# A change to a kernel

A Trainium2 kernel in Tile. Each change is traced through the code before it is run; then its result is given, and at the end why.

## The inputs

From the reference program:

~~~python
kernel_name = 'mk_decoder_postln_d1_seqx_r2_33f22c'
~~~

The reference program's inputs, by name, type and shape:

~~~text
x: float32 [8, 100, 512]
ctx_1024: float32 [8, 722, 512]
L0_attn_key: float32 [1024, 4, 512]
L0_attn_value: float32 [1024, 4, 512]
L0_attn_u_w: float32 [1024, 512]
L0_attn_u_b: float32 [1024]
L0_attn_v_w: float32 [1024, 512]
L0_attn_v_b: float32 [1024]
L0_attn_o_w: float32 [512, 1024]
L0_attn_o_b: float32 [512]
L0_attn_pos: float32 [8, 1023]
L0_attn_zero: float32 [8, 1]
L0_attn_neg: float32 [8, 1023]
L0_xattn_Wq: float32 [512, 512]
L0_xattn_bq: float32 [512]
L0_xattn_Wk: float32 [512, 512]
L0_xattn_bk: float32 [512]
L0_xattn_Wv: float32 [512, 512]
L0_xattn_bv: float32 [512]
L0_xattn_Wo: float32 [512, 512]
L0_xattn_bo: float32 [512]
L0_ffn_W1: float32 [8, 2048, 512]
L0_ffn_W2: float32 [8, 512, 2048]
L0_ffn_Wr: float32 [8, 512]
~~~

## The kernel

This version passes the check below. Parts that the changes do not touch are left out, as marked.

~~~python
import math
from contextlib import ExitStack, contextmanager
import concourse.bass as bass
import concourse.tile as tile
from concourse import mybir
from concourse.masks import make_identity
from concourse._compat import with_exitstack
F32 = mybir.dt.float32
BF16 = mybir.dt.bfloat16
I32 = mybir.dt.int32
AF = mybir.ActivationFunctionType
ALU = mybir.AluOpType
AX = mybir.AxisListType
PE = mybir.EngineType.PE
ACT = mybir.EngineType.Activation
DVE = mybir.EngineType.DVE
POOL = mybir.EngineType.Pool
P = 128
NG = 8
LG = 100
T = NG * LG
HT = T // 2
NT = 7
LT = T - (NT - 1) * P
D = 512
DC = D // P
NH = 8
NHX = 16
DH = D // NHX
NE = 8
NQ = 4
NLAG = 2 * NG - 1
MASKED = -1.0e30
CAP = 256
SLOTS = NE * CAP
ST = CAP // P
NF = 16
FAR = 1.0e6
GATE = D
NUM = GATE + NE
RW = 528
@with_exitstack
def decoder_kernel(
    ctx: ExitStack,
    tc: tile.TileContext,
    x: bass.AP,
    ctxt: bass.AP,
    taps: bass.AP,
    uw: bass.AP,
    vw: bass.AP,
    ow: bass.AP,
    ub: bass.AP,
    vb: bass.AP,
    ob: bass.AP,
    wq: bass.AP,
    wk: bass.AP,
    wv: bass.AP,
    wo: bass.AP,
    bq: bass.AP,
    bk: bass.AP,
    bv: bass.AP,
    bo: bass.AP,
    w1: bass.AP,
    w2: bass.AP,
    wr: bass.AP,
    out: bass.AP,
):
    nc = tc.nc
    const = ctx.enter_context(tc.tile_pool(name="const", bufs=1))
    ring = ctx.enter_context(tc.tile_pool(name="ring", bufs=8))
    main = ctx.enter_context(tc.tile_pool(name="main", bufs=1))
    dram = ctx.enter_context(tc.tile_pool(name="dram", bufs=1, space=bass.MemoryType.DRAM))
    psum = {}
    @contextmanager
    def banks(name, ones, twos):
        with tc.tile_pool(name=f"ps1{name}", bufs=ones, space=bass.MemoryType.PSUM) as p1, \
                tc.tile_pool(name=f"ps2{name}", bufs=twos, space=bass.MemoryType.PSUM) as p2:
            psum[1], psum[2] = p1, p2
            yield
    def bank1(name):
        return psum[1].tile([P, D], F32, tag="b1", name=name)
    def bank2(name):
        return psum[2].tile([P, 2, D], F32, tag="b2", name=name)
    def weights(src, name):
        w = ring.tile([P, DC, D], F32, tag="w", name=name)
        nc.sync.dma_start(w, src)
        return w
    def cols(g):
        return slice(g * LG, (g + 1) * LG)
    def half(h):
        return slice(h * HT, (h + 1) * HT)
    def size(t):
        return P if t < NT - 1 else LT
    def toks(t):
        return slice(t * P, t * P + size(t))
    xrows = x.rearrange("g p d -> (g p) d")
    orows = out.rearrange("g p d -> (g p) d")
    idx = main.tile([P, 2, NT], I32, tag="idx", name="idx")
    most = main.tile([1, 1], I32, tag="most", name="most")
    front = ctx.enter_context(ExitStack())
    kvp = front.enter_context(tc.tile_pool(name="kvp", bufs=1))
    ctx_s = kvp.tile([P, DC, T], F32, tag="ctx_s", name="ctx_s")
    wk_s = ring.tile([P, DC, D], F32, tag="w", name="wk_s")
    nc.sync.dma_start(wk_s[:, 0, :], wk[:, 0, :])
    nc.sync.dma_start(ctx_s[:, 0, :], ctxt[:, 0, :])
    nc.sync.dma_start(wk_s[:, 1:, :], wk[:, 1:, :])
    nc.sync.dma_start(ctx_s[:, 1:, :], ctxt[:, 1:, :])
    xs = main.tile([P, NT, RW], F32, tag="xs", name="xs")
    for a, b in ((0, 4), (4, 6)):
        nc.sync.dma_start(
            xs[:, a:b, :D], xrows[a * P : b * P].rearrange("(t p) d -> p t d", p=P)
        )
    nc.sync.dma_start(xs[:LT, NT - 1, :D], xrows[toks(NT - 1)])
    ident = const.tile([P, P], F32, tag="ident", name="ident")
    make_identity(nc, ident)
    def small(shape, src, name, pool=const):
        t = pool.tile(shape, F32, tag=name, name=name)
        nc.gpsimd.dma_start(t, src)
        return t
    bk_s = small([P, DC], bk, "bk_s")
    vb_s = small([P, NH], vb, "vb_s")
# ... lines 122 to 128 left out
    root = const.tile([P, 2, 4], F32, tag="root", name="root")
    nc.vector.memset(root[:, 0, :], 0.5)
    nc.vector.memset(root[:, 1, :], -0.5)
    eps_s = const.tile([P, 1], F32, tag="eps_s", name="eps_s")
    nc.vector.memset(eps_s, 1e-5)
    ones = const.tile([P, P], F32, tag="ones", name="ones")
    nc.vector.memset(ones, 1.0)
    ident_b = const.tile([LG, LG], BF16, tag="ident_b", name="ident_b")
    nc.vector.tensor_copy(ident_b, ident[:LG, :LG])
    mask = const.tile([LG, LG], BF16, tag="mask", name="mask")
    nc.gpsimd.memset(mask, 0.0)
    nc.gpsimd.affine_select(
        out=mask, in_=mask, compare_op=ALU.is_ge, fill=MASKED, base=0,
        pattern=[[-1, LG]], channel_multiplier=1,
    )
    mask4 = mask.unsqueeze(1).to_broadcast([LG, DC, LG])
    low = const.tile([P, NE, NE], F32, tag="low", name="low")
    nc.gpsimd.memset(low, 1.0)
    nc.gpsimd.affine_select(
        out=low, in_=low, compare_op=ALU.is_gt, fill=0.0, base=0,
        pattern=[[1, NE], [-1, NE]], channel_multiplier=0,
    )
    before = const.tile([P, P], F32, tag="before", name="before")
    nc.gpsimd.memset(before, 1.0)
    nc.gpsimd.affine_select(
        out=before, in_=before, compare_op=ALU.is_gt, fill=0.0, base=0,
        pattern=[[1, P]], channel_multiplier=-1,
    )
    first = const.tile([P, NE], F32, tag="first", name="first")
    cum = const.tile([P, NE], F32, tag="cum", name="cum")
    for e in range(NE):
        nc.vector.memset(first[:, e : e + 1], float(e * CAP))
    nc.vector.tensor_scalar_mul(cum, first, 1.0 / P)
    limit = const.tile([P, NE], F32, tag="limit", name="limit")
    nc.vector.tensor_scalar_add(limit, first, float(CAP))
    number = const.tile([P, NT], I32, tag="number", name="number")
    nc.gpsimd.iota(number, pattern=[[P, NT]], base=0, channel_multiplier=1)
    nc.gpsimd.memset(xs[:, :, GATE:], 0.0)
    nc.gpsimd.tensor_copy(xs[:, :, NUM], number)
    xg = dram.tile([SLOTS, RW], F32, tag="xg", name="xg")
    z = dram.tile([T, D], F32, tag="z", name="z")
    empty = kvp.tile([P, RW], F32, tag="empty", name="empty")
    nc.vector.memset(empty, 0.0)
    nc.vector.memset(empty[:, NUM : NUM + 1], FAR)
    def to_columns(src, dst, t, name, copy):
        n = size(t)
        pt = bank1(name).rearrange("p (c t) -> p c t", c=DC)
        for c in range(DC):
            nc.tensor.transpose(pt[:, c, :n], src[:n, c * P : (c + 1) * P], ident[:n, :n])
        copy(dst[:, :, toks(t)], pt[:, :, :n])
    def norm(t, name, work, engine):
        n = size(t)
        row = xs[:n, t, :D]
        st = work.tile([P, 6], F32, tag="st", name=f"st_{name}_{t}")
        nc.vector.bn_stats(st[:n], row)
        mv = work.tile([P, 2], F32, tag="mv", name=f"mv_{name}_{t}")
        nc.vector.bn_aggr(mv[:n], st[:n])
        rs = work.tile([P, 1], F32, tag="rs", name=f"rs_{name}_{t}")
        nc.vector.tensor_scalar_add(rs[:n], mv[:n, 1:2], 1e-5)
        nc.gpsimd.tensor_tensor(rs[:n], rs[:n], root[:n, 1, :1], ALU.pow)
        engine.tensor_scalar(row, row, mv[:n, 0:1], rs[:n], ALU.subtract, ALU.mult)
    with front:
        vx = kvp.tile([LG, NG, D], F32, tag="vx", name="vx")
        kt = kvp.tile([P, DC, T], F32, tag="mid", name="kt")
        with tc.tile_pool(name="work_a", bufs=2) as work, banks("a", 4, 2):
# ... lines 194 to 197 left out
            def key(o, c):
                for t in range(2):
                    nc.tensor.matmul(
                        pk[o][t][:, :HT], wk_s[:, c, o * P : (o + 1) * P], ctx_s[:, c, half(t)],
                        start=(c == 0), stop=(c == DC - 1),
                    )
            xt = main.tile([P, DC, T], F32, tag="xt", name="xt")
            ss = const.tile([P, NT], F32, tag="ss", name="ss")
            nc.vector.memset(ss, 1.0)
            xns = [work.tile([P, D], F32, tag="xn", name=f"xn_{t}", bufs=NT) for t in range(NT)]
            batches = (range(4), range(4, NT))
            def roots(tiles):
                s4 = ss[:, tiles[0] : tiles[-1] + 1]
                nc.vector.tensor_scalar_mul(s4, s4, 1.0 / D)
                nc.gpsimd.tensor_tensor(s4, s4, root[:, 0, : len(tiles)], ALU.pow)
                nc.vector.tensor_scalar_add(s4, s4, 1e-8)
                nc.vector.reciprocal(s4, s4)
            def scaled(tiles):
                for t in tiles:
                    n = size(t)
                    nc.vector.tensor_scalar_mul(xns[t][:n], xs[:n, t, :D], ss[:n, t : t + 1])
            def key_out(o, t, scalar):
                dst, src, bias = kt[:, o, half(t)], pk[o][t][:, :HT], bk_s[:, o : o + 1]
                if scalar:
                    nc.scalar.activation(dst, src, AF.Identity, bias=bias)
                else:
                    nc.vector.tensor_scalar_add(dst, src, bias)
            with tc.manual_schedule(engines={POOL}):
# ... lines 226 to 255 left out
                gt = kvp.tile([P, NH, T], F32, tag="big", name="gt")
# ... lines 257 to 266 left out
                def features(w, b, h, name):
# ... lines 268 to 277 left out
                    f = work.tile([P, T], F32, tag=name, name=f"{name}_{h}")
# ... lines 279 to 282 left out
                for h in range(NH):
                    v = features(vws[h // 4], vb_s, h, "v")
                    u = features(uws[h // 4], ub_s, h, "u")
                    y = work.tile([P, T], F32, tag="y", name=f"y_{h}")
                    def tap(k):
                        i = h * NLAG + k + NG - 1
                        return taps_s[:, i : i + 1]
# ... lines 290 to 312 left out
            x1t = main.tile([P, DC, T], F32, tag="xt", name="x1t")
            def mixed(t):
                n = size(t)
                po = bank1(f"po_{t}")
                for h in range(NH):
                    nc.tensor.matmul(
                        po[:n], gt[:, h, toks(t)], ows[h // 4][:, h % 4, :],
                        start=(h == 0), stop=(h == NH - 1),
                    )
                nc.vector.tensor_tensor(xs[:n, t, :D], po[:n], xs[:n, t, :D], ALU.add)
                norm(t, "a", work, nc.vector)
            def turned(t):
                n = size(t)
                to_columns(xs[:, t, :], x1t, t, f"x1t_{t}", nc.scalar.copy)
                nc.gpsimd.tensor_tensor(xs[:n, t, :D], xs[:n, t, :D], bo_s[:n], ALU.add)
            qa = kvp.tile([P, 2, DC, T], F32, tag="big", name="qa")
            qt, at = qa[:, 0], qa[:, 1]
            def queries(t):
                for o in range(DC):
                    pq = bank1(f"pq_{t}_{o}")
                    for c in range(DC):
                        nc.tensor.matmul(
                            pq[:, :HT], wq_s[:, c, o * P : (o + 1) * P], x1t[:, c, half(t)],
                            start=(c == 0), stop=(c == DC - 1),
                        )
                    nc.scalar.activation(
                        qt[:, o, half(t)], pq[:, :HT], AF.Identity, bias=bq_s[:, o : o + 1]
                    )
# ... lines 341 to 348 left out
        with tc.tile_pool(name="work_b", bufs=2) as work, banks("b", 2, 3):
            scale = 1.0 / math.sqrt(DH)
            def weigh(g, i):
                if i == 0:
                    pr[g] = work.tile([LG, NHX, LG], F32, tag="pr", name=f"pr_{g}", bufs=3)
# ... lines 354 to 366 left out
                top = work.tile([LG, 2, DC], F32, tag="top", name=f"top_{g}_{i}", bufs=3)
# ... lines 368 to 375 left out
                sums = work.tile([LG, 8], F32, tag="sums", name=f"sums_{g}_{i}", bufs=3)
# ... lines 377 to 381 left out
            def turn(g, i):
                if i == 0:
                    prt[g] = work.tile([LG, NHX, LG], F32, tag="prt", name=f"prt_{g}", bufs=2)
                pt = bank2(f"pt_{g}_{i}")
                for k in range(8):
                    nc.tensor.transpose(
                        pt[:LG, k // 4, cols(k % 4)], pr[g][:, 8 * i + k, :], ident[:LG, :LG]
                    )
                nc.scalar.copy(
                    prt[g][:, 8 * i : 8 * i + 8, :].rearrange("p (r c) s -> p r (c s)", r=2),
                    pt[:LG, :, :HT],
                )
            def attend(g):
                av = bank1(f"av_{g}")
                for c in range(DC):
                    for r in range(4):
                        rows = slice(DH * r, DH * (r + 1))
                        nc.tensor.matmul(
                            av[rows, cols(c)],
                            vx[:, g, c * P + DH * r : c * P + DH * (r + 1)],
                            prt[g][:, 4 * r + c, :],
                            start=True, stop=True, skip_group_check=True,
                        )
                nc.scalar.copy(at[:, :, cols(g)], av[:, :HT].rearrange("p (c t) -> p c t", c=DC))
            x2t = main.tile([P, DC, T], F32, tag="xt", name="x2t")
            def project(t, engine):
                n = size(t)
                po = bank1(f"pw_{t}")
                for c in range(DC):
                    nc.tensor.matmul(
                        po[:n], at[:, c, toks(t)], wo_s[:, c, :], start=(c == 0), stop=(c == DC - 1)
                    )
                nc.vector.tensor_tensor(xs[:n, t, :D], po[:n], xs[:n, t, :D], ALU.add)
                norm(t, "b", work, engine)
            sel = work.tile([P, NT, NE], F32, tag="sel", name="sel", bufs=1)
            lgs = {}
            def logits(t, tiles):
                n = size(t)
                to_columns(xs[:, t, :], x2t, t, f"x2t_{t}", nc.scalar.copy)
                nc.scalar.dma_start(z[toks(t), :], xs[:n, t, :D])
                pl = bank1(f"pl_{t}")
                for c in range(DC):
                    nc.tensor.matmul(
                        pl[:n, :NE], x2t[:, c, toks(t)], wr_s[:, c, :], start=(c == 0), stop=(c == DC - 1)
                    )
                if t == tiles[0]:
                    lgs[tiles] = work.tile([P, len(tiles), NE], F32, tag="lg", name=f"lg_{t}")
                    if tiles[-1] == NT - 1:
                        nc.vector.memset(lgs[tiles], 0.0)
                nc.vector.tensor_copy(lgs[tiles][:n, t - tiles[0], :], pl[:n, :NE])
            def route(tiles):
                m, a = len(tiles), tiles[0]
                lg = lgs[tiles]
                name = f"{a}"
                def over_experts(t):
                    return t.unsqueeze(2).to_broadcast([P, m, NE])
                def over_tiles(t, k=m):
                    return t.unsqueeze(1).to_broadcast([t.shape[0], k, NE])
                red = work.tile([P, m], F32, tag="red", name=f"red_{name}")
                ex = work.tile([P, m, NE], F32, tag="ex", name=f"ex_{name}")
                nc.vector.tensor_reduce(red, lg, AX.X, ALU.max)
                nc.vector.tensor_tensor(ex, lg, over_experts(red), ALU.subtract)
                nc.scalar.activation(ex, ex, AF.Exp)
                rk = work.tile([P, m, NE, NE], F32, tag="rk", name=f"rk_{name}", bufs=1)
                tie = work.tile([P, m, NE, NE], F32, tag="tie", name=f"tie_{name}", bufs=1)
                other = lg.unsqueeze(2).to_broadcast([P, m, NE, NE])
                own = lg.unsqueeze(3).to_broadcast([P, m, NE, NE])
                nc.vector.tensor_tensor(tie, other, own, ALU.is_equal)
                nc.vector.tensor_tensor(
                    tie.rearrange("p g e f -> p g (e f)"),
                    tie.rearrange("p g e f -> p g (e f)"),
                    low.rearrange("p e f -> p (e f)").unsqueeze(1).to_broadcast([P, m, NE * NE]),
                    ALU.mult,
                )
                nc.vector.tensor_tensor(rk, other, own, ALU.is_gt)
                nc.vector.tensor_tensor(rk, rk, tie, ALU.add)
                s = sel[:, a : a + m, :]
                nc.vector.tensor_reduce(s, rk, AX.X, ALU.add)
# ... lines 460 to 462 left out
                def count(lhs, rhs, i, j, first_one):
                    nc.tensor.matmul(
                        pc[:, i * NE : j * NE], lhs, rhs, start=first_one, stop=True, skip_group_check=True
                    )
# ... lines 467 to 478 left out
                slot = work.tile([P, m, NE], F32, tag="slot", name=f"slot_{name}")
                lohi = work.tile([P, 2, m], F32, tag="lohi", name=f"lohi_{name}")
                pcs = pc[:, : m * NE].rearrange("p (g e) -> p g e", g=m)
                nc.vector.tensor_tensor(slot, pcs, over_tiles(limit), ALU.is_ge)
                nc.vector.scalar_tensor_tensor(slot, slot, FAR, pcs, ALU.mult, ALU.add)
                nc.vector.tensor_tensor(slot, slot, s, ALU.mult)
                nc.vector.tensor_reduce(lohi[:, 0, :], slot, AX.X, ALU.add)
                nc.vector.tensor_reduce(lohi[:, 1, :], slot, AX.X, ALU.max)
                nc.vector.tensor_tensor(lohi[:, 0, :], lohi[:, 0, :], lohi[:, 1, :], ALU.subtract)
                nc.vector.tensor_copy(idx[:, :, a : a + m], lohi)
                for t in tiles:
                    n = size(t)
                    for k in range(2):
                        i = nc.gpsimd.indirect_dma_start(
                            out=xg,
                            out_offset=bass.IndirectOffsetOnAxis(ap=idx[:n, k, t : t + 1], axis=0),
                            in_=xs[:n, t, :],
                            in_offset=None,
                            bounds_check=SLOTS - 1,
                            oob_is_err=False,
                        )
                        for j in put:
                            tc.declare_no_dep(i.ins, j, reason="no slot is used twice")
                        put.append(i.ins)
                for i in range(whole):
                    nc.vector.tensor_tensor(cum, cum, s[:, i, :], ALU.add)
                if whole < m:
                    pn = bank1("pn")
                    nc.tensor.matmul(pn[:, :NE], ones, cum, start=True, stop=False)
                    nc.tensor.matmul(pn[:, :NE], ones[:LT], s[:LT, whole, :], start=False, stop=True)
                    load = work.tile([1, NE], F32, tag="load", name="load", bufs=1)
                    nc.vector.tensor_tensor(load, pn[:1, :NE], first[:1], ALU.subtract)
                    red1 = work.tile([1, 1], F32, tag="red1", name="red1", bufs=1)
                    nc.vector.tensor_reduce(red1, load, AX.X, ALU.max)
                    nc.vector.tensor_copy(most, red1)
            pr, prt, put = {}, {}, []
            ready = {g: [t for t in range(NT) if min(NG - 1, (t * P + size(t) - 1) // LG) == g] for g in range(NG)}
            first_tiles, next_tiles, last_tiles = (0, 1, 2), (3, 4), (5, 6)
            routed = {t: b for b in (first_tiles, next_tiles, last_tiles) for t in b}
            with tc.manual_schedule(engines={PE}):
                for g in range(2):
                    weigh(g, 0)
                    weigh(g, 1)
                for g in range(NG + 1):
# ... lines 523 to 527 left out
                    if g > 0:
                        for t in ready[g - 1]:
                            project(t, nc.vector if t >= 4 else nc.gpsimd)
                    if g + 2 < NG:
                        weigh(g + 2, 1)
# ... lines 533 to 540 left out
                for t in last_tiles:
                    logits(t, last_tiles)
                route(last_tiles)
    ctx.enter_context(banks("c", 4, 2))
    with ExitStack() as fast:
        work = fast.enter_context(tc.tile_pool(name="work_d", bufs=2))
        ring2 = fast.enter_context(tc.tile_pool(name="ring2", bufs=4))
        rings = [ring] * 8 + [ring2] * 4
        nth = [0]
        def expert_weights(src, name):
            w = rings[nth[0] % len(rings)].tile([P, DC, D], F32, tag="w", name=name)
            nth[0] += 1
            nc.sync.dma_start(w, src)
            return w
        def gather_columns(e):
            rows = work.tile([P, ST, RW], F32, tag="rows", name=f"rows_{e}")
            nc.scalar.dma_start(
                rows, xg[e * CAP : (e + 1) * CAP, :].rearrange("(s p) d -> p s d", p=P)
            )
            xe = work.tile([P, DC, CAP], F32, tag="xe", name=f"xe_{e}")
            for s in range(ST):
                pt = bank1(f"xe_{e}_{s}").rearrange("p (c t) -> p c t", c=DC)
                for c in range(DC):
                    nc.tensor.transpose(pt[:, c, :], rows[:, s, c * P : (c + 1) * P], ident)
                nc.vector.tensor_copy(xe[:, :, s * P : (s + 1) * P], pt)
            gs = work.tile([P, ST], F32, tag="gs", name=f"gs_{e}", bufs=3)
            nc.vector.tensor_copy(gs, rows[:, :, GATE + e])
            to = work.tile([P, ST], I32, tag="to", name=f"to_{e}", bufs=3)
            nc.vector.tensor_copy(to, rows[:, :, NUM])
            return xe, gs, to
        def hidden(e, xe, w):
            ht = work.tile([P, NF, CAP], F32, tag="ht", name=f"ht_{e}")
            for f2 in range(NF // 2):
                ph = bank1(f"ph_{e}_{f2}").rearrange("p (i n) -> p i n", i=2)
                for i in range(2):
                    q, f = divmod(2 * f2 + i, DC)
                    for c in range(DC):
                        nc.tensor.matmul(
                            ph[:, i, :], w[q][:, c, f * P : (f + 1) * P], xe[:, c, :],
                            start=(c == 0), stop=(c == DC - 1),
                        )
                nc.scalar.activation(ht[:, 2 * f2 : 2 * f2 + 2, :], ph, AF.Silu)
            return ht
        def outputs(e, w, ht, gs, to):
            for s in range(ST):
                py = bank1(f"py_{e}_{s}")
                for f in range(NF):
                    nc.tensor.matmul(
                        py, ht[:, f, s * P : (s + 1) * P], w[f // DC][:, f % DC, :],
                        start=(f == 0), stop=(f == NF - 1),
                    )
                ys = work.tile([P, D], F32, tag="ys", name=f"ys_{e}_{s}")
                nc.vector.tensor_scalar_mul(ys, py, gs[:, s : s + 1])
                nc.gpsimd.indirect_dma_start(
                    out=z,
                    out_offset=bass.IndirectOffsetOnAxis(ap=to[:, s : s + 1], axis=0),
                    in_=ys,
                    in_offset=None,
                    bounds_check=T - 1,
                    oob_is_err=False,
                    compute_op=ALU.add,
                )
        pending = None
        for e in range(NE):
            xe, gs, to = gather_columns(e)
            w1_s = [expert_weights(w1[e, q], f"w1_{e}_{q}") for q in range(NQ)]
            w2_s = [expert_weights(w2[e, q], f"w2_{e}_{q}") for q in range(NQ)]
            ht = hidden(e, xe, w1_s)
            if pending is not None:
                outputs(*pending)
            pending = (e, w2_s, ht, gs, to)
        outputs(*pending)
        for t in range(NT):
            n = size(t)
            zl = work.tile([P, D], F32, tag="zl", name=f"zl_{t}", bufs=NT)
            (nc.scalar if t % 2 else nc.sync).dma_start(zl[:n], z[toks(t), :])
            st = work.tile([P, 6], F32, tag="st", name=f"st_d_{t}", bufs=3)
            nc.vector.bn_stats(st[:n], zl[:n])
            mv = work.tile([P, 2], F32, tag="mv", name=f"mv_d_{t}", bufs=3)
            nc.vector.bn_aggr(mv[:n], st[:n])
            rs = work.tile([P, 1], F32, tag="rs", name=f"rs_d_{t}", bufs=3)
            nc.vector.tensor_scalar_add(rs[:n], mv[:n, 1:2], 1e-5)
            nc.gpsimd.tensor_tensor(rs[:n], rs[:n], root[:n, 1, :1], ALU.pow)
            mu = work.tile([P, 1], F32, tag="mu", name=f"mu_d_{t}", bufs=3)
            nc.vector.tensor_scalar(mu[:n], mv[:n, 0:1], rs[:n], -1.0, ALU.mult, ALU.mult)
            nc.scalar.activation(zl[:n], zl[:n], AF.Identity, bias=mu[:n], scale=rs[:n])
            (nc.scalar if t % 2 else nc.sync).dma_start(orows[toks(t), :], zl[:n])
    fullest = nc.values_load(most[:1, :1], min_val=0, max_val=T)
    with tc.If(fullest > CAP), tc.tile_pool(name="work_e", bufs=2) as work:
        acc = work.tile([P, DC, T], F32, tag="acc", name="acc", bufs=1)
        nc.gpsimd.tensor_copy(acc, x2t)
        selc = work.tile([NE, NE, P], F32, tag="sel", name="sel", bufs=1)
        nc.vector.tensor_copy(selc, ident[:NE, :NE].unsqueeze(2).to_broadcast([NE, NE, P]))
        pg = bank2("pg")
        for t in range(NT):
            n = size(t)
            nc.tensor.transpose(
                pg[:NE, t // 4, t % 4 * P : t % 4 * P + n], xs[:n, t, GATE : GATE + NE], ident[:n, :n]
            )
        gtr = work.tile([NE, T], F32, tag="gtr", name="gtr", bufs=1)
        nc.vector.tensor_copy(gtr[:, :D], pg[:NE, 0, :])
        nc.vector.tensor_copy(gtr[:, D:], pg[:NE, 1, : T - D])
        gates = work.tile([P, NE, T], F32, tag="gates", name="gates", bufs=1)
        for e in range(NE):
            pb = bank2(f"pb_{e}")
            for t in range(2):
                nc.tensor.matmul(pb[:, t, :HT], selc[:, e, :], gtr[:, half(t)], start=True, stop=True)
            copy = nc.scalar.copy if e % 2 else nc.vector.tensor_copy
            copy(gates[:, e, :].rearrange("p (t n) -> p t n", t=2), pb[:, :, :HT])
        def hidden(e, q, t, w):
            ht = work.tile([P, DC, HT], F32, tag="ht", name=f"ht_{e}_{q}_{t}", bufs=3)
            for f2 in range(2):
                ph = bank2(f"ph_{e}_{q}_{t}_{f2}")
                for i in range(2):
                    f = 2 * f2 + i
                    for c in range(DC):
                        nc.tensor.matmul(
                            ph[:, i, :HT], w[:, c, f * P : (f + 1) * P], x2t[:, c, half(t)],
                            start=(c == 0), stop=(c == DC - 1),
                        )
                hh = ht[:, 2 * f2 : 2 * f2 + 2, :]
                nc.scalar.activation(hh, ph[:, :, :HT], AF.Silu)
                nc.vector.tensor_tensor(
                    hh, hh, gates[:, e, half(t)].unsqueeze(1).to_broadcast([P, 2, HT]), ALU.mult
                )
            return ht
        def contribute(e, q, t, w, ht):
            for o in range(DC):
                py = bank1(f"py_{e}_{q}_{t}_{o}")
                for f in range(DC):
                    nc.tensor.matmul(
                        py[:, :HT], w[:, f, o * P : (o + 1) * P], ht[:, f, :],
                        start=(f == 0), stop=(f == DC - 1),
                    )
                nc.vector.tensor_tensor(acc[:, o, half(t)], py[:, :HT], acc[:, o, half(t)], ALU.add)
        pending = None
        for e in range(NE):
            for q in range(NQ):
                w1_s = weights(w1[e, q], f"w1_{e}_{q}")
                w2_s = weights(w2[e, q], f"w2_{e}_{q}")
                for t in range(2):
                    ht = hidden(e, q, t, w1_s)
                    if pending is not None:
                        contribute(*pending)
                    pending = (e, q, t, w2_s, ht)
        contribute(*pending)
        for t in range(NT):
            n = size(t)
            pz = bank1(f"pz_{t}")
            for c in range(DC):
                nc.tensor.transpose(pz[:n, c * P : (c + 1) * P], acc[:, c, toks(t)], ident)
            st = work.tile([P, 6], F32, tag="st", name=f"st_c_{t}")
            nc.vector.bn_stats(st[:n], pz[:n])
            mv = work.tile([P, 2], F32, tag="mv", name=f"mv_c_{t}")
            nc.vector.bn_aggr(mv[:n], st[:n])
            rs = work.tile([P, 1], F32, tag="rs", name=f"rs_c_{t}")
            nc.scalar.activation(rs[:n], mv[:n, 1:2], AF.Sqrt, bias=eps_s[:n])
            nc.vector.reciprocal(rs[:n], rs[:n])
            zr = work.tile([P, D], F32, tag="zr", name=f"zr_{t}", bufs=3)
            nc.vector.tensor_scalar(zr[:n], pz[:n], mv[:n, 0:1], rs[:n], ALU.subtract, ALU.mult)
            nc.sync.dma_start(orows[toks(t), :], zr[:n])
def _layout(np, inputs):
    a = {k: np.asarray(v) for k, v in inputs.items()}
    def columns(m):
        return m.reshape(m.shape[0], DC, P).transpose(2, 1, 0)
    def features(w):
        return w.reshape(2, D, DC, P).transpose(0, 3, 2, 1)
    return [
        ("x", a["x"]),
        ("ctxt", columns(a["ctx_1024"][:, :LG].reshape(T, D))),
        ("taps", np.concatenate(
            [a["L0_attn_neg"][:, : NG - 1][:, ::-1], a["L0_attn_zero"], a["L0_attn_pos"][:, : NG - 1]], axis=1
        )),
        ("uw", features(a["L0_attn_u_w"])),
        ("vw", features(a["L0_attn_v_w"])),
        ("ow", a["L0_attn_o_w"].reshape(D, 2, DC, P).transpose(1, 3, 2, 0)),
        ("ub", a["L0_attn_u_b"].reshape(NH, P).T),
        ("vb", a["L0_attn_v_b"].reshape(NH, P).T),
        ("ob", a["L0_attn_o_b"]),
        ("wq", columns(a["L0_xattn_Wq"])),
        ("wk", columns(a["L0_xattn_Wk"])),
        ("wv", columns(a["L0_xattn_Wv"])),
        ("wo", columns(a["L0_xattn_Wo"])),
        ("bq", a["L0_xattn_bq"].reshape(DC, P).T),
        ("bk", a["L0_xattn_bk"].reshape(DC, P).T),
        ("bv", a["L0_xattn_bv"]),
        ("bo", a["L0_xattn_bo"]),
        ("w1", a["L0_ffn_W1"].reshape(NE, NQ, D, DC, P).transpose(0, 1, 4, 3, 2)),
        ("w2", a["L0_ffn_W2"].reshape(NE, D, NQ, DC, P).transpose(0, 2, 4, 3, 1)),
        ("wr", columns(a["L0_ffn_Wr"])),
    ]
def kernel(**inputs):
# ... lines 733 to 739 left out
    for name, value in _layout(_np, inputs):
        value = _np.ascontiguousarray(value)
        arrays[f"in_{name}_dram"] = value
        args.append(
            nc.dram_tensor(
# ... lines 745 to 747 left out
    args.append(nc.dram_tensor("out_0_dram", (NG, LG, D), F32, kind="ExternalOutput").ap())
# ... lines 749 to 753 left out
~~~

## The check

Each version is built for the chip and then run in the instruction-level simulator with its race detector on. The run must end, and the outputs must be finite and agree with the reference within bounds. A version can fail by a data race, a semaphore race, a deadlock, NaN or inf, wrong values, a read of memory that it has not written, or a refusal by the build. The simulator fills memory that was never written with NaN and refuses most reads of bytes that still belong to an earlier tile. Tile gives a tile its slot at its first write; tiles of one tag take their slots in the order in which the code first writes them, while other ready work may be reordered; a deadlock over slots is found when the kernel is built.

## Change 1, to the kernel above

~~~diff
--- before.py
+++ after.py
@@ -35,6 +35,13 @@
 SLOTS = NE * CAP
 ST = CAP // P
 NF = 16
+PLANS = (
+    (240, 240, 240, 240, 208, 192, 160, 128),
+    (208,) * NE,
+    (256, 256, 240, 224, 192, 176, 144, 128),
+    (CAP,) * NE,
+)
+NP = len(PLANS)
 FAR = 1.0e6
 GATE = D
 NUM = GATE + NE
@@ -96,7 +103,9 @@
     xrows = x.rearrange("g p d -> (g p) d")
     orows = out.rearrange("g p d -> (g p) d")
     idx = main.tile([P, 2, NT], I32, tag="idx", name="idx")
-    most = main.tile([1, 1], I32, tag="most", name="most")
+    order = main.tile([1, NE], I32, tag="order", name="order")
+    plan = main.tile([1, 1], I32, tag="plan", name="plan")
+    place = main.tile([P, NE, NE], F32, tag="place", name="place")
     front = ctx.enter_context(ExitStack())
     kvp = front.enter_context(tc.tile_pool(name="kvp", bufs=1))
     ctx_s = kvp.tile([P, DC, T], F32, tag="ctx_s", name="ctx_s")
@@ -159,6 +168,12 @@
     for e in range(NE):
         nc.vector.memset(first[:, e : e + 1], float(e * CAP))
     nc.vector.tensor_scalar_mul(cum, first, 1.0 / P)
+    nums = const.tile([P, NE], F32, tag="nums", name="nums")
+    room = const.tile([1, NP, NE], F32, tag="room", name="room")
+    for e in range(NE):
+        nc.vector.memset(nums[:, e : e + 1], float(e))
+        for p in range(NP):
+            nc.vector.memset(room[:, p, e : e + 1], float(PLANS[p][e]))
     limit = const.tile([P, NE], F32, tag="limit", name="limit")
     nc.vector.tensor_scalar_add(limit, first, float(CAP))
     number = const.tile([P, NT], I32, tag="number", name="number")
@@ -429,6 +444,48 @@
                     if tiles[-1] == NT - 1:
                         nc.vector.memset(lgs[tiles], 0.0)
                 nc.vector.tensor_copy(lgs[tiles][:n, t - tiles[0], :], pl[:n, :NE])
+            def rank_experts(ends):
+                shape = [P, NE, NE]
+                load = work.tile([P, NE], F32, tag="load", name="load", bufs=1)
+                nc.vector.tensor_tensor(load, ends, first, ALU.subtract)
+                other = load.unsqueeze(1).to_broadcast(shape)
+                own = load.unsqueeze(2).to_broadcast(shape)
+                eq = work.tile(shape, F32, tag="eq", name="eq", bufs=1)
+                nc.vector.tensor_tensor(eq, other, own, ALU.is_equal)
+                nc.vector.tensor_tensor(eq, eq, low, ALU.mult)
+                more = work.tile(shape, F32, tag="more", name="more", bufs=1)
+                nc.vector.tensor_tensor(more, other, own, ALU.is_gt)
+                nc.vector.tensor_tensor(more, more, eq, ALU.add)
+                rank = work.tile([P, NE], F32, tag="rank", name="rank", bufs=1)
+                nc.vector.tensor_reduce(rank, more, AX.X, ALU.add)
+                nc.vector.tensor_tensor(
+                    place, rank.unsqueeze(1).to_broadcast(shape),
+                    nums.unsqueeze(2).to_broadcast(shape), ALU.is_equal,
+                )
+                one = [1, NE, NE]
+                pick = work.tile(one, F32, tag="pick", name="pick", bufs=1)
+                nc.vector.tensor_tensor(
+                    pick, place[:1], nums[:1].unsqueeze(1).to_broadcast(one), ALU.mult
+                )
+                red = work.tile([1, NE], F32, tag="kth", name="kth", bufs=1)
+                nc.vector.tensor_reduce(red, pick, AX.X, ALU.add)
+                nc.vector.tensor_copy(order, red)
+                nc.vector.tensor_tensor(
+                    pick, place[:1], load[:1].unsqueeze(1).to_broadcast(one), ALU.mult
+                )
+                sorted_loads = work.tile([1, NE], F32, tag="sorted", name="sorted", bufs=1)
+                nc.vector.tensor_reduce(sorted_loads, pick, AX.X, ALU.add)
+                over = work.tile([1, NP, NE], F32, tag="over", name="over", bufs=1)
+                nc.vector.tensor_tensor(
+                    over, sorted_loads.unsqueeze(1).to_broadcast([1, NP, NE]), room, ALU.is_gt
+                )
+                full = work.tile([1, NP], F32, tag="full", name="full", bufs=1)
+                nc.vector.tensor_reduce(full, over, AX.X, ALU.max)
+                nc.vector.scalar_tensor_tensor(full, full, float(NP), nums[:1, :NP], ALU.mult, ALU.add)
+                nc.vector.tensor_scalar(full, full, float(NP), None, ALU.min)
+                best = work.tile([1, 1], F32, tag="best", name="best", bufs=1)
+                nc.vector.tensor_reduce(best, full, AX.X, ALU.min)
+                nc.vector.tensor_copy(plan, best)
             def route(tiles):
                 m, a = len(tiles), tiles[0]
                 lg = lgs[tiles]
@@ -506,11 +563,7 @@
                     pn = bank1("pn")
                     nc.tensor.matmul(pn[:, :NE], ones, cum, start=True, stop=False)
                     nc.tensor.matmul(pn[:, :NE], ones[:LT], s[:LT, whole, :], start=False, stop=True)
-                    load = work.tile([1, NE], F32, tag="load", name="load", bufs=1)
-                    nc.vector.tensor_tensor(load, pn[:1, :NE], first[:1], ALU.subtract)
-                    red1 = work.tile([1, 1], F32, tag="red1", name="red1", bufs=1)
-                    nc.vector.tensor_reduce(red1, load, AX.X, ALU.max)
-                    nc.vector.tensor_copy(most, red1)
+                    rank_experts(pn[:, :NE])
             pr, prt, put = {}, {}, []
             ready = {g: [t for t in range(NT) if min(NG - 1, (t * P + size(t) - 1) // LG) == g] for g in range(NG)}
             first_tiles, next_tiles, last_tiles = (0, 1, 2), (3, 4), (5, 6)
@@ -541,92 +594,159 @@
                 for t in last_tiles:
                     logits(t, last_tiles)
                 route(last_tiles)
-    ctx.enter_context(banks("c", 4, 2))
-    with ExitStack() as fast:
-        work = fast.enter_context(tc.tile_pool(name="work_d", bufs=2))
-        ring2 = fast.enter_context(tc.tile_pool(name="ring2", bufs=4))
-        rings = [ring] * 8 + [ring2] * 4
-        nth = [0]
-        def expert_weights(src, name):
-            w = rings[nth[0] % len(rings)].tile([P, DC, D], F32, tag="w", name=name)
+    both = (mybir.EngineType.SP, POOL)
+    _, nth_expert = nc.values_load_multi_w_load_instructions(
+        order[:1, :], engines=both, min_val=0, max_val=NE - 1
+    )
+    taken = nc.values_load(plan[:1, :1], min_val=0, max_val=NP)
+    work = ctx.enter_context(tc.tile_pool(name="work_d", bufs=2))
+    ring2 = ctx.enter_context(tc.tile_pool(name="ring2", bufs=4))
+    rings = [ring] * 8 + [ring2] * 4
+    nth = [0]
+    def expert_weights(src, k, name):
+        ws = []
+        for q in range(NQ):
+            w = rings[nth[0] % len(rings)].tile([P, DC, D], F32, tag="w", name=f"{name}_{k}_{q}")
             nth[0] += 1
-            nc.sync.dma_start(w, src)
-            return w
-        def gather_columns(e):
-            rows = work.tile([P, ST, RW], F32, tag="rows", name=f"rows_{e}")
-            nc.scalar.dma_start(
-                rows, xg[e * CAP : (e + 1) * CAP, :].rearrange("(s p) d -> p s d", p=P)
-            )
-            xe = work.tile([P, DC, CAP], F32, tag="xe", name=f"xe_{e}")
-            for s in range(ST):
-                pt = bank1(f"xe_{e}_{s}").rearrange("p (c t) -> p c t", c=DC)
-                for c in range(DC):
-                    nc.tensor.transpose(pt[:, c, :], rows[:, s, c * P : (c + 1) * P], ident)
-                nc.vector.tensor_copy(xe[:, :, s * P : (s + 1) * P], pt)
-            gs = work.tile([P, ST], F32, tag="gs", name=f"gs_{e}", bufs=3)
-            nc.vector.tensor_copy(gs, rows[:, :, GATE + e])
-            to = work.tile([P, ST], I32, tag="to", name=f"to_{e}", bufs=3)
-            nc.vector.tensor_copy(to, rows[:, :, NUM])
-            return xe, gs, to
-        def hidden(e, xe, w):
-            ht = work.tile([P, NF, CAP], F32, tag="ht", name=f"ht_{e}")
+            nc.sync.dma_start(w, src[bass.ds(nth_expert[k], 1), q].rearrange("e p c d -> p (e c) d"))
+            ws.append(w)
+        return ws
+    def fetch(k):
+        rows = work.tile([P, ST, RW], F32, tag="rows", name=f"rows_{k}")
+        nc.gpsimd.dma_start(
+            rows,
+            xg.rearrange("(e s p) d -> e s p d", e=NE, p=P)[bass.ds(nth_expert[k], 1)]
+            .rearrange("e s p d -> p (e s) d"),
+        )
+        g8 = work.tile([P, ST, NE], F32, tag="g8", name=f"g8_{k}")
+        nc.vector.tensor_tensor(
+            g8, rows[:, :, GATE : GATE + NE],
+            place[:, k, :].unsqueeze(1).to_broadcast([P, ST, NE]), ALU.mult,
+        )
+        gs = work.tile([P, ST], F32, tag="gs", name=f"gs_{k}", bufs=4)
+        nc.vector.tensor_reduce(gs, g8, AX.X, ALU.add)
+        to = work.tile([P, ST], I32, tag="to", name=f"to_{k}", bufs=4)
+        nc.vector.tensor_copy(to, rows[:, :, NUM])
+        return rows, gs, to
+    def expert_columns(k, rows, ps):
+        xe = work.tile([P, DC, CAP], F32, tag="xe", name=f"xe_{k}")
+        for s in range(ST):
+            pt = ps.tile([P, DC, P], F32, tag="ph", name=f"xe_{k}_{s}")
+            for c in range(DC):
+                nc.tensor.transpose(pt[:, c, :], rows[:, s, c * P : (c + 1) * P], ident)
+            nc.vector.tensor_copy(xe[:, :, s * P : (s + 1) * P], pt)
+        return xe
+    fetched = {k: fetch(k) for k in range(2)}
+    firsts, seconds = {0: expert_weights(w1, 0, "w1")}, {0: expert_weights(w2, 0, "w2")}
+    firsts[1] = expert_weights(w1, 1, "w1")
+    with tc.tile_pool(name="ps_x", bufs=2, space=bass.MemoryType.PSUM) as ps, \
+            tc.manual_schedule(engines={PE}):
+        xes = {k: expert_columns(k, fetched[k][0], ps) for k in range(2)}
+    def sparse(widths):
+        inner = ExitStack()
+        ps = inner.enter_context(tc.tile_pool(name="ps_d", bufs=4, space=bass.MemoryType.PSUM))
+        tmp = inner.enter_context(tc.tile_pool(name="work_f", bufs=2))
+        def hidden(k, w):
+            n = widths[k]
+            ht = tmp.tile([P, NF, CAP], F32, tag="ht", name=f"ht_{k}", bufs=1)
             for f2 in range(NF // 2):
-                ph = bank1(f"ph_{e}_{f2}").rearrange("p (i n) -> p i n", i=2)
+                ph = ps.tile([P, 2, CAP], F32, tag="ph", name=f"ph_{k}_{f2}")
                 for i in range(2):
                     q, f = divmod(2 * f2 + i, DC)
                     for c in range(DC):
                         nc.tensor.matmul(
-                            ph[:, i, :], w[q][:, c, f * P : (f + 1) * P], xe[:, c, :],
+                            ph[:, i, :n], w[q][:, c, f * P : (f + 1) * P], xes[k][:, c, :n],
                             start=(c == 0), stop=(c == DC - 1),
                         )
-                nc.scalar.activation(ht[:, 2 * f2 : 2 * f2 + 2, :], ph, AF.Silu)
+                nc.scalar.activation(ht[:, 2 * f2 : 2 * f2 + 2, :n], ph[:, :, :n], AF.Silu)
             return ht
-        def outputs(e, w, ht, gs, to):
-            for s in range(ST):
-                py = bank1(f"py_{e}_{s}")
-                for f in range(NF):
-                    nc.tensor.matmul(
-                        py, ht[:, f, s * P : (s + 1) * P], w[f // DC][:, f % DC, :],
-                        start=(f == 0), stop=(f == NF - 1),
-                    )
-                ys = work.tile([P, D], F32, tag="ys", name=f"ys_{e}_{s}")
-                nc.vector.tensor_scalar_mul(ys, py, gs[:, s : s + 1])
-                nc.gpsimd.indirect_dma_start(
-                    out=z,
-                    out_offset=bass.IndirectOffsetOnAxis(ap=to[:, s : s + 1], axis=0),
-                    in_=ys,
-                    in_offset=None,
-                    bounds_check=T - 1,
-                    oob_is_err=False,
-                    compute_op=ALU.add,
-                )
-        pending = None
-        for e in range(NE):
-            xe, gs, to = gather_columns(e)
-            w1_s = [expert_weights(w1[e, q], f"w1_{e}_{q}") for q in range(NQ)]
-            w2_s = [expert_weights(w2[e, q], f"w2_{e}_{q}") for q in range(NQ)]
-            ht = hidden(e, xe, w1_s)
-            if pending is not None:
-                outputs(*pending)
-            pending = (e, w2_s, ht, gs, to)
-        outputs(*pending)
+        def give(k, s, rows):
+            _, gs, to = fetched[k]
+            ys = tmp.tile([P, D], F32, tag="ys", name=f"ys_{k}_{s}")
+            nc.vector.tensor_scalar_mul(ys, rows, gs[:, s : s + 1])
+            nc.gpsimd.indirect_dma_start(
+                out=z,
+                out_offset=bass.IndirectOffsetOnAxis(ap=to[:, s : s + 1], axis=0),
+                in_=ys,
+                in_offset=None,
+                bounds_check=T - 1,
+                oob_is_err=False,
+                compute_op=ALU.add,
+            )
+        def outputs(k, w, ht):
+            n = widths[k]
+            if n % P == 0:
+                for s in range(n // P):
+                    py = ps.tile([P, D], F32, tag="py", name=f"py_{k}_{s}")
+                    for f in range(NF):
+                        nc.tensor.matmul(
+                            py, ht[:, f, s * P : (s + 1) * P], w[f // DC][:, f % DC, :],
+                            start=(f == 0), stop=(f == NF - 1),
+                        )
+                    give(k, s, py)
+                return None
+            py = [ps.tile([P, D], F32, tag="py", name=f"py_{k}_{o}") for o in range(DC)]
+            def add(f, o):
+                nc.tensor.matmul(
+                    py[o][:, :n], w[f // DC][:, f % DC, o * P : (o + 1) * P], ht[:, f, :n],
+                    start=(f == 0), stop=(f == NF - 1),
+                )
+            for f in range(NF - DC):
+                for o in range(DC):
+                    add(f, o)
+            yt = tmp.tile([P, DC, CAP], F32, tag="yt", name=f"yt_{k}")
+            if n < CAP:
+                nc.gpsimd.memset(yt[:, :, n:], 0.0)
+            for o in range(DC):
+                for f in range(NF - DC, NF):
+                    add(f, o)
+                nc.vector.tensor_copy(yt[:, o, :n], py[o][:, :n])
+            return yt
+        def turned_outputs(k, yt):
+            for s in range((widths[k] + P - 1) // P):
+                pr = ps.tile([P, D], F32, tag="ph", name=f"pr_{k}_{s}")
+                for c in range(DC):
+                    nc.tensor.transpose(
+                        pr[:, c * P : (c + 1) * P], yt[:, c, s * P : (s + 1) * P], ident
+                    )
+                give(k, s, pr)
+        yts = {}
+        with tc.manual_schedule(engines={PE}):
+            for k in range(NE):
+                if k > 0:
+                    seconds[k] = expert_weights(w2, k, "w2")
+                    if k + 1 < NE:
+                        firsts[k + 1] = expert_weights(w1, k + 1, "w1")
+                if k + 1 < NE and k > 0:
+                    fetched[k + 1] = fetch(k + 1)
+                ht = hidden(k, firsts[k])
+                if k + 1 < NE and k > 0:
+                    xes[k + 1] = expert_columns(k + 1, fetched[k + 1][0], ps)
+                if k > 0 and yts[k - 1] is not None:
+                    turned_outputs(k - 1, yts[k - 1])
+                yts[k] = outputs(k, seconds[k], ht)
+            if yts[NE - 1] is not None:
+                turned_outputs(NE - 1, yts[NE - 1])
         for t in range(NT):
             n = size(t)
-            zl = work.tile([P, D], F32, tag="zl", name=f"zl_{t}", bufs=NT)
+            zl = tmp.tile([P, D], F32, tag="zl", name=f"zl_{t}", bufs=NT)
             (nc.scalar if t % 2 else nc.sync).dma_start(zl[:n], z[toks(t), :])
-            st = work.tile([P, 6], F32, tag="st", name=f"st_d_{t}", bufs=3)
+            st = tmp.tile([P, 6], F32, tag="st", name=f"st_d_{t}", bufs=3)
             nc.vector.bn_stats(st[:n], zl[:n])
-            mv = work.tile([P, 2], F32, tag="mv", name=f"mv_d_{t}", bufs=3)
+            mv = tmp.tile([P, 2], F32, tag="mv", name=f"mv_d_{t}", bufs=3)
             nc.vector.bn_aggr(mv[:n], st[:n])
-            rs = work.tile([P, 1], F32, tag="rs", name=f"rs_d_{t}", bufs=3)
+            rs = tmp.tile([P, 1], F32, tag="rs", name=f"rs_d_{t}", bufs=3)
             nc.vector.tensor_scalar_add(rs[:n], mv[:n, 1:2], 1e-5)
             nc.gpsimd.tensor_tensor(rs[:n], rs[:n], root[:n, 1, :1], ALU.pow)
-            mu = work.tile([P, 1], F32, tag="mu", name=f"mu_d_{t}", bufs=3)
+            mu = tmp.tile([P, 1], F32, tag="mu", name=f"mu_d_{t}", bufs=3)
             nc.vector.tensor_scalar(mu[:n], mv[:n, 0:1], rs[:n], -1.0, ALU.mult, ALU.mult)
             nc.scalar.activation(zl[:n], zl[:n], AF.Identity, bias=mu[:n], scale=rs[:n])
             (nc.scalar if t % 2 else nc.sync).dma_start(orows[toks(t), :], zl[:n])
-    fullest = nc.values_load(most[:1, :1], min_val=0, max_val=T)
-    with tc.If(fullest > CAP), tc.tile_pool(name="work_e", bufs=2) as work:
+        inner.close()
+    def dense():
+        inner = ExitStack()
+        work = inner.enter_context(tc.tile_pool(name="work_e", bufs=2))
+        inner.enter_context(banks("e", 4, 2))
         acc = work.tile([P, DC, T], F32, tag="acc", name="acc", bufs=1)
         nc.gpsimd.tensor_copy(acc, x2t)
         selc = work.tile([NE, NE, P], F32, tag="sel", name="sel", bufs=1)
@@ -640,13 +760,15 @@
         gtr = work.tile([NE, T], F32, tag="gtr", name="gtr", bufs=1)
         nc.vector.tensor_copy(gtr[:, :D], pg[:NE, 0, :])
         nc.vector.tensor_copy(gtr[:, D:], pg[:NE, 1, : T - D])
-        gates = work.tile([P, NE, T], F32, tag="gates", name="gates", bufs=1)
+        pairs = [ring2.tile([P, DC, D], F32, tag="w", name=f"gates_{i}") for i in range(NE // 2)]
+        def gates(e):
+            return pairs[e // 2].rearrange("p c d -> p (c d)")[:, e % 2 * T : (e % 2 + 1) * T]
         for e in range(NE):
             pb = bank2(f"pb_{e}")
             for t in range(2):
                 nc.tensor.matmul(pb[:, t, :HT], selc[:, e, :], gtr[:, half(t)], start=True, stop=True)
             copy = nc.scalar.copy if e % 2 else nc.vector.tensor_copy
-            copy(gates[:, e, :].rearrange("p (t n) -> p t n", t=2), pb[:, :, :HT])
+            copy(gates(e).rearrange("p (t n) -> p t n", t=2), pb[:, :, :HT])
         def hidden(e, q, t, w):
             ht = work.tile([P, DC, HT], F32, tag="ht", name=f"ht_{e}_{q}_{t}", bufs=3)
             for f2 in range(2):
@@ -661,7 +783,7 @@
                 hh = ht[:, 2 * f2 : 2 * f2 + 2, :]
                 nc.scalar.activation(hh, ph[:, :, :HT], AF.Silu)
                 nc.vector.tensor_tensor(
-                    hh, hh, gates[:, e, half(t)].unsqueeze(1).to_broadcast([P, 2, HT]), ALU.mult
+                    hh, hh, gates(e)[:, half(t)].unsqueeze(1).to_broadcast([P, 2, HT]), ALU.mult
                 )
             return ht
         def contribute(e, q, t, w, ht):
@@ -699,6 +821,12 @@
             zr = work.tile([P, D], F32, tag="zr", name=f"zr_{t}", bufs=3)
             nc.vector.tensor_scalar(zr[:n], pz[:n], mv[:n, 0:1], rs[:n], ALU.subtract, ALU.mult)
             nc.sync.dma_start(orows[toks(t), :], zr[:n])
+        inner.close()
+    for arm in tc.Switch(taken, n=NP + 1):
+        if arm < NP:
+            sparse(PLANS[arm])
+        else:
+            dense()
 def _layout(np, inputs):
     a = {k: np.asarray(v) for k, v in inputs.items()}
     def columns(m):
~~~

### Trace

1. Hunks in order.
 - `PLANS`, `NP`: four width lists, Python only.
 - `most` becomes `order`, `plan`, `place` in `main`.
 - `nums`, `room` in `const`.
 - `rank_experts` added, using `pn` and small `work_b` tags.
 - `route` calls it in place of the maximum.
 - The sparse path is split. Registers, pools `work_d`/`ring2`, `fetch`, `expert_columns`, the first three weight sets and `ps_x` come before a branch. `sparse(widths)` holds the rest, with `ps_d` and `work_f`.
 - `dense()` takes `gates` from `ring2`.
 - `tc.Switch(taken, n=NP + 1)` traces `sparse` four times and `dense` once.

2. Does `rank_experts` compute a permutation? `other[e,f] = load[f]`, `own[e,f] = load[e]`, and `low` is 1 where f < e. `rank[e]` counts larger loads plus earlier ties, so ranks are distinct. `place[k,e]` is `rank[e] == k`, and `order[k]` sums `e * place`. Loads are integer sums in fp32, so equality is exact. `load` reads one PSUM operand and one SBUF operand, which VectorE may do. `ones` has 128 columns, so `pn` is filled on all partitions and `place` is full on all of them.

3. Is `plan` within the branch range? `full` is 0 or 1 per plan; `full*4 + nums` gives p when the plan fits and at least 4 otherwise. After the min with 4 and the min-reduce it lies in 0..4, matching `max_val=NP` and the five arms. Every byte of `nums` and `room` is memset first.

4. Are the dynamic reads right? `src[bass.ds(nth_expert[k], 1), q]` is [1, P, DC, D], rearranged to [P, DC, D]. Registers are loaded for SP and POOL; `nc.sync` loads weights and `nc.gpsimd` loads rows. `g8` times `place[:, k, :]` picks the expert's gate. Empty rows carry gate 0 and `FAR`, so `bounds_check=T - 1` drops them.

5. Do narrowed widths read unwritten bytes? For n=240, `ht[:, f, :n]` and `py[o][:, :n]` are read as written; `yt[:, :, n:]` is memset, so both transposes read full blocks. For n=128, `n // P` is 1 and only columns 0..127 of `ht` are read. For n=256 all columns exist. The `give` call for an omitted second block concerns only empty slots, because the loads fit. No NaN source here.

6. PSUM. `ps_x` uses two banks and closes. `ps_d`: `ph` is 2*256*4 = 2048 B by 4, `py` 2048 B by 4, eight banks. `banks("e", 4, 2)` is 4 + 2*2 = 8, in another arm, after `inner.close()`. Groups within one `ph` bank run sequentially: group i=0 ends before i=1 starts, so its cleared bits do not matter.

7. SBUF after `front`: `ring` 65536, `ring2` 32768, `xs` 14784, `xt` 12800, `work_d` about 17 KB, constants around 9 KB at most from visible shapes. `work_f` adds 16384 + 4096 + 8192 + 14336 = 43008 B, and a little more for `st`, `mv`, `rs` and `mu`. The sum is near 195 KB against 208 KiB. `work_e` is about 45 KB: `acc` 12800, `selc` 4096, `gtr` 3200, `ht` 19200, `zr` 6144. Two `gates(e)` need 1600 of the 2048 floats of their tile. Space is not the visible fault. The `work_b` total is left open because `route` and `weigh` are partly left out; its growth is about 1 KB.

8. Weight slots in one arm, taken alone. `nth` is 12 on entering arm 0. At k=1, `seconds[1]` takes indices 0–3 of `ring`, in place of `firsts[0]`, last read by `hidden(0)`. `firsts[2]` takes `ring` in place of `seconds[0]`, last read by `outputs(0)`. At k=2, `seconds[2]` takes `ring2` after `hidden(1)`. At k=7 there is no `firsts[8]`. PE order has each reader earlier than the dependent need, so this rotation alone would not cycle.

9. The shared counter: one arm takes 7*4 + 6*4 = 52 tiles, and 52 mod 12 = 4, so arm 1 enters at index 4 and arm 2 at 8. Arm 1: `firsts[2]` goes to `ring2`, waiting for `hidden(1)`, itself independent of it. Arm 2: `seconds[1]` goes to `ring2` after `hidden(1)`, before `outputs(1)`. Neither rotation cycles by itself.

10. Now the same tiles across arms. `firsts[0]`, `seconds[0]`, `firsts[1]` are written once, before the Switch. `ring` has bufs=8, and those first two sets fill all eight slots; `firsts[1]` fills `ring2`'s four. The loop `for arm in tc.Switch(...)` traces `hidden(0, firsts[0])` in arm 0, and again in arms 1, 2 and 3. So the readers of `firsts[0]` extend into arm 3.

11. When is its slot released? A tile's release depends on all its accessors. In arm 0, k=1, `seconds[1]` must make its first write in `ring`, where every slot is held by `firsts[0]` or `seconds[0]`. The release of `firsts[0]` needs the `hidden(0)` matmuls of arms 1 to 3, which are traced after arm 0's body. Arm contents are a unit that cannot be interleaved with outside instructions, so those matmuls cannot be brought forward. `seconds[1]` waits for later arms, and later arms wait for arm 0 to be scheduled: a cycle over slots.

12. Could a spare slot exist? No for `ring`: 8 of 8. `xe` shows the same: bufs=2, `xe_0` and `xe_1` both read by `hidden(0)` and `hidden(1)` in every sparse arm, while arm 0 writes `xe_2` at k=1. `gs` and `to` with bufs=4 hold tiles 0 and 1 likewise; `gs_2` and `gs_3` fit, `gs_4` needs `gs_0`, which every arm's `give(0, ...)` reads. `rows` is different: `rows_0` and `rows_1` are read only before the Switch, so it rotates.

13. Would arms be treated as alternatives, each starting from one snapshot of slots? At run time one arm executes, so the hardware would accept that. No printed line establishes such a snapshot, and the Python closes over the same tile objects. If the slot were instead freed after arm 0's own readers, arm 1's `firsts[0]` would name a slot already given to `seconds[1]`. The earlier kernel had one `tc.If` whose body rotated slots of tiles with no later reader, so it never raised this.

14. Remaining places. DRAM `z` accumulates go through the same `indirect_dma_start` with tracked accesses. `dense` reads `x2t`, still live in `main`. Its `gates` tiles also need `ring2` slots, held by `firsts[1]`, whose readers are all in arms before it.

15. Ranking: arithmetic, shapes, banks and single-arm rotation close. The fault met first is the slot wait of `seconds[1]` (or `xe_2`) in arm 0 on tiles that later arms still read, found at build time. The forecast is a deadlock, the remaining doubt being whether the branch construct keeps slot state per arm.

Verdict before the run: it deadlocks (chance of passing: 40 in 100).

### Result

The version deadlocked.

~~~text
DeadlockException: Deadlock detected!
Tile w2_1_0_2289 (needed by I-2290, InstDMACopy from kernel.py::611) is waiting for a slot of tag 'w' of pool 'ring' (bufs=8); all of that tag's slots are held by w1_0_0_2068, w1_0_1_2070, w1_0_2_2072, w1_0_3_2074, w2_0_0_2076, w2_0_1_2078, w2_0_2_2080, w2_0_3_2082.
Tile xe_2_2394 (needed by I-2400, InstTensorCopy from kernel.py::637) is waiting for a slot of tag 'xe' of pool 'work_d' (bufs=2); all of that tag's slots are held by xe_0_2097, xe_1_2110.
Tile yt_3_2903 (needed by I-2904, InstMemset from kernel.py::699) is waiting for a slot of tag 'yt' of pool 'work_f' (bufs=2); all of that tag's slots are held by yt_1_2479, yt_2_2691.
Tile rows_5_2941 (needed by I-2942, InstDMACopy from kernel.py::616) is waiting for a slot of tag 'rows' of pool 'work_d' (bufs=2); all of that tag's slots are held by rows_3_2517, rows_4_2729.
Tile to_4_2735 (needed by I-2736, InstTensorCopy from kernel.py::629) is waiting for a slot of tag 'to' of pool 'work_d' (bufs=4); all of that tag's slots are held by to_0_2058, to_1_2066, to_2_2311, to_3_2523.
Tile gs_4_2733 (needed by I-2734, InstTensorReduce from kernel.py::627) is waiting for a slot of tag 'gs' of pool 'work_d' (bufs=4); all of that tag's slots are held by gs_0_2056, gs_1_2064, gs_2_2309, gs_3_2521.
If the tiles on a line above must be live at the same time, raise bufs= for their tag or give some of them another tag.
  line 877, in kernel: with _tile.TileContext(nc) as tc:
~~~

## Trying a fix

Steps 10 to 12 found it: `w2_1_0` needs a `ring` slot, but `w1_0_*` and `w2_0_*` hold all 8; `xe_2` likewise meets `xe_0`, `xe_1` (bufs=2), and `gs_4`, `to_4` meet four. Tiles that arms rotate must be written inside each arm.

~~~diff
--- before.py
+++ after.py
@@ -637,12 +637,9 @@
             nc.vector.tensor_copy(xe[:, :, s * P : (s + 1) * P], pt)
         return xe
-    fetched = {k: fetch(k) for k in range(2)}
-    firsts, seconds = {0: expert_weights(w1, 0, "w1")}, {0: expert_weights(w2, 0, "w2")}
-    firsts[1] = expert_weights(w1, 1, "w1")
-    with tc.tile_pool(name="ps_x", bufs=2, space=bass.MemoryType.PSUM) as ps, \
-            tc.manual_schedule(engines={PE}):
-        xes = {k: expert_columns(k, fetched[k][0], ps) for k in range(2)}
     def sparse(widths):
         inner = ExitStack()
+        fetched = {k: fetch(k) for k in range(2)}
+        firsts, seconds = {0: expert_weights(w1, 0, "w1")}, {0: expert_weights(w2, 0, "w2")}
+        firsts[1] = expert_weights(w1, 1, "w1")
         ps = inner.enter_context(tc.tile_pool(name="ps_d", bufs=4, space=bass.MemoryType.PSUM))
         tmp = inner.enter_context(tc.tile_pool(name="work_f", bufs=2))
@@ -713,4 +710,5 @@
         yts = {}
         with tc.manual_schedule(engines={PE}):
+            xes = {k: expert_columns(k, fetched[k][0], ps) for k in range(2)}
             for k in range(NE):
                 if k > 0:
~~~

Each arm now owns its 64 weight tiles, and a set of four takes the slots of the set three earlier, whose PE reader comes first. `xe`, `gs` and `to` also end inside the arm. PSUM stays at eight banks, since `ps_x` goes and the first transposes use `ph`; SBUF is unchanged. The remaining risk is how the branch carries slots and waits from an arm that is not taken into the next, and any value error hidden so far. Chance of passing: 66 in 100.

The patched version passed the check.

The patched version passes, which bears out the cause, though it was not run on a chip. The patch cures the fault for the check. It gives up the loads and transposes for k=0 and 1 ahead of the branch, so none can overlap the wait for `taken`. "must be written inside each arm" is too strong: `rows_0` and `rows_1` were written before the branch under a tag that the arms rotate, but no arm reads them, and the message shows both `rows` slots already passed on to `rows_3` and `rows_4`.

## Why change 1 failed

The rule comes from Tile's scheme, where a tile's release depends on all its accessors, and the message bears it out: a slot stays taken while its tile has a reader still to come, even one in an arm that excludes the arm asking for the slot. Before the change the code that wrote and read each expert's tiles was traced once, inside `fast`, and the `tc.If` body read none of them.

On a chip. The build stops while the instructions are being ordered, so no program exists and nothing reaches a chip.

The trace in hindsight. Steps 10 to 12 decided it, and they hold but for "`gs_4` needs `gs_0`" in step 12: `gs_4` could take any of the four slots that the message lists, and only arm 0 reads `gs_2` and `gs_3`.

Step 14 stops short at "`ring2` slots, held by `firsts[1]`". `seconds[2]` asks for those slots next, in arm 0, and would wait there too, since arms 1 to 3 still read `firsts[1]`.

The message settles step 13's doubt: the first sparse arm does not get a slot state of its own that ignores readers in later arms. In the patched version those readers belong to each arm's own tiles, and the check passes. Step 7 left the `work_b` total open on left-out lines; the verdict did not rest on it.

To carry over. When a change moves tile writes ahead of a multi-arm branch, list every arm that reads those tiles, and check at least that the slots not held by tiles that any arm, or code after the branch, still reads are enough for the new tiles of the same pool and tag that an arm has live at once.
